# A change to a kernel

A Trainium2 kernel in raw Bass. Each change is traced through the code before it is run; then its result is given, and at the end why.

## The inputs

From the reference program:

~~~python
kernel_name = 'mk_recurrent_d1_jaxref_r4_b4a310'
~~~

The reference program's inputs, by name, type and shape:

~~~text
L0_attn_x: float32 [8, 512, 512]
L0_attn_Wq: float32 [512, 512]
L0_attn_Wk: float32 [512, 512]
L0_attn_Wv: float32 [512, 512]
L0_attn_Wo: float32 [512, 512]
L0_ffn_w_fc: float32 [2048, 512]
L0_ffn_w_proj: float32 [512, 2048]
~~~

## The kernel

This version passes the check below. Parts that the changes do not touch are left out, as marked.

~~~python
from contextlib import ExitStack
import concourse.bass as bass
from concourse import mybir
F32 = mybir.dt.float32
F16 = mybir.dt.float16
BF16 = mybir.dt.bfloat16
ALU = mybir.AluOpType
ACT = mybir.ActivationFunctionType
AX_X = mybir.AxisListType.X
P = 128
NB, S, D = 8, 512, 512
H, DK = 16, 32
NF = DK // 2
F = 4 * D
NT = S // P
ND = D // P
FC = F // P
HS = P // NF
GH = P // DK
NG = H // GH
KS = 3 * DK
SPLITS = 3
KM = KS + SPLITS
INV_GROW = 4096.0
# ... lines 25 to 30 stand in the diff
ROUNDS += [r for h in range(0, H, 4) for r in ((0, h, 4), (1, h, 2), (1, h + 2, 2))]
NR = len(ROUNDS)
SHORT = [r for r in range(NR) if ROUNDS[r][0] == 0]
LONG = [r for r in range(NR) if ROUNDS[r][0] > 0]
SUM_LAG = 2
UP_BANKS = (1, 0, 2)
# ... lines 37 to 42 left out
NSQ = len(SQ_SLOTS)
# ... lines 44 to 47 left out
N_ABS = 8
# ... lines 49 to 56 left out
LAST_BANKS = (3, 4, 5, 0)
DOWN_PER_HEAD = 4
DOWN_BEFORE_MAXIMA = DOWN_BESIDE_SCORES + 8
X_BANKS = (3, 4, 5, 2)
def program(nc, x, w_q, w_k, w_v, w_o, w_fc, w_proj, rope_cos, rope_sin, out, norm_row):
    with ExitStack() as ctx:
        def sb(name, shape, dt):
            return ctx.enter_context(nc.sbuf_tensor(name, shape, dt))
        def sem(name):
            return ctx.enter_context(nc.semaphore(name))
        qkT = sb("qkT", [P, 2, 2, ND, 2, 2, P], F16)
        voT = sb("voT", [P, 2, 2, ND, D], F16)
        fcT = sb("fcT", [P, ND, F], F16)
        projT = sb("projT", [P, FC, D], F16)
# ... lines 71 to 78 left out
        xr_buf = sb("xr_buf", [P, NT, D], F32)
        x_sb = xr_buf[:]
        rope_sum = xr_buf[:].rearrange("p (a b) t -> p a b t", a=2)
        xh_buf = sb("xh_buf", [P, NT, D], F32)
        xhat = xh_buf[:]
        xT = sb("xT", [P, 2, ND, S], F16)
# ... lines 85 to 104 left out
        v_sb = sb("v_sb", [P, NT, D], F32)
        ctxT = sb("ctxT", [P, 2, NG, S], F16)
        gate = sb("gate", [P, NT, D], F32)
        resid = sb("resid", [P, 2, D], F32)
        w_rowsum = sb("w_rowsum", [P, D], F16)
        ident16 = sb("ident16", [P, P], F16)
        ident32 = sb("ident32", [P, P], F32)
        mask_q = sb("mask_q", [P, P], BF16)
        selector = sb("selector", [SPLITS * H, H, DK], F16)
        ones32 = sb("ones32", [P, 1], F32)
# ... lines 115 to 121 left out
        w_part = ffn[:].rearrange("p k t -> p (k t)")[:, 0:2 * N_ABS]
        w_all = sb("w_all", [P, 6], F32)
        scl = sb("scl", [P, 20], F32)
        raw_attn = [gate[:], ctxT[:].rearrange("p a b t -> p (a b t)").bitcast(F32).rearrange("p (a t) -> p a t", a=ND),
                    v_sb[:], xhat]
        raw_fc = stacks[:].rearrange("p a h t -> p (a h t)").bitcast(F32).rearrange("p (c d) -> p c d", c=FC)
# ... lines 128 to 135 stand in the diff
        st_region = [banks[:, 0:3, :].rearrange("p b c -> p (b c)"), banks[:, 3:6, :].rearrange("p b c -> p (b c)")]
        w_dma = [sem(f"w_dma{i}") for i in range(6)]
        tab_dma, ones_dma = sem("tab_dma"), sem("ones_dma")
        consts = sem("consts")
        w_max_ready, w_max_all = sem("w_max_ready"), sem("w_max_all")
# ... lines 141 to 149 stand in the diff
        resid_dma = [sem("resid_dma0"), sem("resid_dma1")]
        stack_dma = [sem("stack_dma0"), sem("stack_dma1")]
        bn_ready, mv_ready, ln_step = sem("bn_ready"), sem("mv_ready"), sem("ln_step")
        xhat_ready, row_dma, rows_dma = sem("xhat_ready"), sem("row_dma"), sem("rows_dma")
        xT_ps, xhi_ready, xlo_ready = sem("xT_ps"), sem("xhi_ready"), sem("xlo_ready")
        rope_row_ready = sem("rope_row_ready")
        qk_ps, rope_prod_ready, rope_sum_ready = sem("qk_ps"), sem("rope_prod_ready"), sem("rope_sum_ready")
# ... lines 157 to 168 left out
        selector_step = sem("selector_step")
        maxT_ps, maxT_ready = sem("maxT_ps"), sem("maxT_ready")
        sums_read, ffn_step, var_ready, rstd_ready = sem("sums_read"), sem("ffn_step"), sem("var_ready"), sem("rstd_ready")
        ln_ready = sem("ln_ready")
        centred, tanh_ready, gate_ready = sem("centred"), sem("tanh_ready"), sem("gate_ready")
        st_ps, probs_ready, probs_masked, pv_ps = sem("st_ps"), sem("probs_ready"), sem("probs_masked"), sem("pv_ps")
# ... lines 175 to 181 stand in the diff
        n_first = len(units)
        units += [("fc", o) for o in range(0, FC, 2)]
        units += [("proj", o, f) for o in (0, 2, 1, 3) for f in range(0, 4, 2)]
        n_tern = len(units) - n_first
        units += [("attn", 3, o) for o in range(ND)]
        n_units = len(units)
# ... lines 188 to 207 stand in the diff
            return raw_proj[:, unit[1], unit[2] * 512:(unit[2] + 2) * 512]
        block = ctx.enter_context(nc.Block())
        @block.sync
        def _(sp):
            def load_weight(raw, w, n):
                sp.dma_start(raw, w.rearrange("(c p) d -> p c d", p=P)).then_inc(w_dma[n], 16)
# ... lines 214 to 238 left out
            def body(b, first=False, last=False):
# ... lines 240 to 245 left out
                for pair in range(4):
# ... lines 247 to 249 left out
                    if pair % 2 == 0 and first:
                        sp.wait_ge(w_unit_ready, n_first + FC // 4 * (1 + pair // 2))
# ... lines 252 to 256 left out
                    for third, part in enumerate(order):
                        for half in range(2):
                            row = third * DK + half * NF
                            sp.dma_start(stack[row:row + NF, heads, :], split_buf[:, pair % 2, 2 * part + half, :]
# ... lines 261 to 285 left out
            sp.wait_ge(out_dma, NB * NT * 16)
        @block.tensor
        def _(pe):
            pe.wait_ge(consts, 1)
            def turn_weights(first, end):
# ... lines 291 to 300 stand in the diff
                    mm.then_inc(w_turned, 1)
            def spread_largest(k, m, bank):
                pe.wait_ge(w_max_ready, k + 1)
# ... lines 304 to 310 stand in the diff
                for f in range(FC):
                    mm = pe.matmul(banks[:, 7, :], ones16[:], projT[:, f, :], start=(f == 0), stop=(f == FC - 1))
                mm.then_inc(rowsum_ps, 1)
            def three_products(out_ap, hi_lo, n, key):
                for c in range(n):
                    for k, (a, r) in enumerate(((0, 0), (0, 1), (1, 0))):
                        lhs, rhs = hi_lo(a, r, c)
                        mm = pe.matmul(out_ap, lhs, rhs, start=(c == 0 and k == 0), stop=(c == n - 1 and k == 2))
                return mm
            def out_projection(b):
                for t in range(NT):
# ... lines 322 to 325 left out
                    three_products(banks[:, 6 + t % 2, :],
                                   lambda a, r, c: (ctxT[:, a, c, t * P:(t + 1) * P], voT[:, 1, r, c, :]),
                                   NG, "o").then_inc(wo_ps, 1)
            def turn_tokens(b, t, first=False):
# ... lines 330 to 334 left out
                for c in range(ND):
                    mm = pe.transpose(banks[:, X_BANKS[t], c * P:(c + 1) * P], xhat[:, t, c * P:(c + 1) * P], ident32[:])
                mm.then_inc(xT_ps, 1)
            def last_out_products(b, t, groups):
                for c in groups:
                    for k, (a, r) in enumerate(((0, 0), (0, 1), (1, 0))):
                        mm = pe.matmul(banks[:, LAST_BANKS[t], :], ctxT[:, a, c, t * P:(t + 1) * P], voT[:, 1, r, c, :],
                                       start=(c == 0 and k == 0), stop=(c == NG - 1 and k == 2))
                return mm
# ... lines 344 to 350 left out
            def body(b, first=False, last=False):
                for t in range(NT):
                    pe.wait_ge(xlo_ready, b * NT + t + 1)
                    if t == 0 and first:
                        pe.wait_ge(w_kept, ND)
# ... lines 356 to 359 left out
                    three_products(banks[:, t % 2, :],
                                   lambda a, r, c: (xT[:, a, c, t * P:(t + 1) * P], voT[:, 0, r, c, :]),
                                   ND, "v").then_inc(v_ps, 1)
# ... lines 363 to 366 left out
                for pair in range(4):
                    if pair >= 2:
                        pe.wait_ge(rope_prod_ready, b * 16 + 4 * (pair - 2) + 4)
                    if first:
                        pe.wait_ge(w_kept, ND + 2 * pair + 2)
                    for half in range(2):
                        three_products(banks[:, 2 + 2 * (pair % 2) + half, :],
                                       lambda a, r, c: (qkT[:, pair // 2, r, c, pair % 2, half, :], xT[:, a, c, :]),
# ... lines 375 to 386 stand in the diff
                    out_projection(b - 1)
                def score_round(r):
                    i, h0, n = ROUNDS[r]
                    if S_BANKS[r % NSB] in UP_BANKS and r < NSB:
                        pe.wait_ge(sq_ready, b * FC + UP_END[S_BANKS[r % NSB]])
                    if r == 0:
                        for s in stack_dma:
                            pe.wait_ge(s, (b + 1) * 192)
                        pe.wait_ge(rope_prod_ready, b * 16 + 16)
# ... lines 396 to 400 left out
                    bank = banks[:, S_BANKS[r % NSB], 0:n * keys]
# ... lines 402 to 406 left out
                    else:
                        diagonal = bank.rearrange("p (h k) -> p h k", h=n)[:, :, i * P:keys]
                        mask = mask_q[:].unsqueeze(1).broadcast_to([P, n, P])
                    pe.matmul(diagonal, ident16[:], mask, start=False, stop=True).then_inc(s_ps, 1)
                for f in range(FC):
                    if f < 2:
                        pe.wait_ge(v_ready, b * NT + 3 + f)
                    elif f < NUB:
                        pe.wait_ge(rope_prod_ready, b * 16 + 12)
                    else:
# ... lines 417 to 424 stand in the diff
                                           start=(c == 0 and part == 0), stop=(c == ND - 1 and part == 1))
# ... lines 426 to 431 stand in the diff
                    for t in range(NT):
                        if t == 0:
                            if not first:
                                pe.wait_ge(scaled_ready, b * NT)
                            pe.wait_ge(sq_ready, b * FC + FC - 2)
# ... lines 437 to 443 left out
                        for f, part in order:
# ... lines 445 to 448 left out
                            if t < NT - 1:
                                pe.matmul(banks[:, 0, t:t + 1], lhs, ones16[:, 0:1], **ends)
                            mm = pe.matmul(banks[:, 6 + t % 2, :], lhs, projT[:, f, :], **ends)
                            if ends["stop"]:
                                mm.then_inc(down_ps, 1)
# ... lines 454 to 469 left out
                for i in range(NT):
                    mm = pe.transpose(banks16[0:SPLITS * H, 1, i * P:(i + 1) * P],
                                      max_parts[:, i].rearrange("p s h -> p (s h)"), ident16[:])
                mm.then_inc(maxT_ps, 1)
                for f in range(FC):
                    for part in range(2):
                        pe.matmul(banks[:, 0, NT - 1:NT], hid[:, part, f, S - P:S], ones16[:, 0:1],
                                  start=(f == 0 and part == 0), stop=(f == FC - 1 and part == 1))
                pe.wait_ge(sq_added, b * (FC - 1) + FC - 1)
                for t in range(NT):
                    mm = pe.matmul(banks[:, 0, NT + t:NT + t + 1], sq_sum[:, t * P:(t + 1) * P], ones32[:], start=True, stop=True)
                mm.then_inc(sq_ps, 1)
# ... lines 482 to 486 left out
                def scores(h):
# ... lines 488 to 496 left out
                    for j in (0, 1, 3, 2):
                        at, n = KEY_COLS[j], S - j * P
                        mm = pe.matmul(ps[:, at:at + n], k_stack[0:KM, h, j * P:(j + 1) * P], q_stack[0:KM, h, j * P:S],
                                       start=True, stop=True)
                    mm.then_inc(st_ps, 1)
                def turn_inverses():
                    pe.wait_ge(inv_split, b + 1)
                    pe.wait_ge(centred, b * NT + NT - 1)
                    for i in range(NT):
                        mm = pe.transpose(banks16[0:SPLITS * H, 6, i * P:(i + 1) * P],
                                          inv_parts[:, i].rearrange("p s h -> p (s h)"), ident16[:])
                    mm.then_inc(invT_ps, 1)
                def weigh(g, j):
# ... lines 510 to 518 left out
                    if j == 1:
                        if g == 0:
                            pe.wait_ge(centred, b * NT + NT)
                        pe.matmul(banks[:, 7, :], selector[:, GH * g:GH * (g + 1), :].rearrange("p h d -> p (h d)"), invT,
                                  start=True, stop=True).then_inc(spread_ps, 1)
                    at, n = KEY_COLS[j], S - j * P
                    for k in range(GH):
                        head = GH * g + k
                        mm = pe.matmul(banks[k * DK:(k + 1) * DK, 6, j * P:S], v_sb[:, j, head * DK:(head + 1) * DK],
                                       probs[:, g % 2, k, at:at + n], start=(j == 0), stop=(j == NT - 1),
                                       tile_position=(0, k * DK))
                    if j == NT - 1:
                        mm.then_inc(pv_ps, 1)
# ... lines 532 to 556 left out
            turn_weights(0, ND)
# ... lines 558 to 562 left out
                body(b)
            body(NB - 1, last=True)
            last_out_projection(NB - 1)
        @block.scalar
        def _(act):
            def keep_weights(u):
# ... lines 569 to 582 stand in the diff
                    if m >= 2:
                        mm = nc.scalar.copy(voT[:, m - 2, :, :, o * P:(o + 1) * P], src)
                    for part, half in [(p, h) for p in range(2) for h in range(2)] if m < 2 else []:
                        part_src = src[:, part].rearrange("p c (h f two) -> p c f h two", h=GH, two=2)[:, :, :, :, half]
                        dst = qkT[:, m, part, :, o // 2, half, :].rearrange("p c (f h) -> p c f h", h=HS)
                        mm = nc.scalar.copy(dst[:, :, :, GH * (o % 2):GH * (o % 2) + GH], part_src)
                mm.then_inc(w_kept, 1)
            def sum_magnitudes(k):
                width = F * D // P // N_ABS
                if k == 0:
                    act.wait_ge(w_dma[5], 16)
                else:
# ... lines 595 to 606 stand in the diff
                                     bias=ln[:, 7, t:t + 1]).then_inc(xhat_ready, 1)
            def split_tokens(b):
                for t in range(NT):
                    act.wait_ge(xT_ps, b * NT + t + 1)
                    nc.scalar.copy(xT[:, 0, :, t * P:(t + 1) * P],
                                   banks[:, X_BANKS[t], :].rearrange("p (c n) -> p c n", c=ND)).then_inc(xhi_ready, 1)
            for t in range(NT):
                normalise(0, t)
            for u in range(ND):
                keep_weights(u)
            split_tokens(0)
            def body(b, first=False, last=False):
                for t in range(NT):
                    act.wait_ge(v_ps, b * NT + t + 1)
                    nc.scalar.activation(v_sb[:, t, :], banks[:, t % 2, :], ACT.Copy, scale=norm_c[:, t:t + 1]).then_inc(v_ready, 1)
                    for u in TURNS_AFTER_V[t] if first else []:
# ... lines 623 to 642 stand in the diff
                            act.wait_ge(stack_dma[pair % 2], b * 192 + 96)
# ... lines 644 to 649 stand in the diff
                    if b == 1 and f == 0:
                        act.wait_ge(w_unit_ready, n_units)
                    if f > NSQ:
                        act.wait_ge(sq_added, b * (FC - 1) + f - NSQ)
                    dst = sq_sum[:] if f == 0 else squares[f % NSQ]
                    nc.scalar.activation(dst, banks[:, UP_BANKS[f % NUB], :], ACT.Square, scale=col(INV_G)).then_inc(sq_ready, 1)
                for f in range(FC):
# ... lines 657 to 671 stand in the diff
                square(FC - 1)
                if first:
                    act.wait_ge(rowsum_ps, 1)
                    nc.scalar.copy(w_rowsum[:], banks[:, 7, :]).then_inc(rowsum_kept, 1)
                for r, (i, h0, n) in enumerate(ROUNDS):
                    keys = (i + 1) * P
                    if r in SHORT:
                        act.wait_ge(shifted, b * len(SHORT) + SHORT.index(r) + 1)
                        block = banks[:, S_BANKS[r % NSB], 0:n * keys]
                        nc.scalar.activation(block, block, ACT.Exp, scale=col(EXP_SCALE)).then_inc(short_exp, 1)
                    else:
# ... lines 683 to 686 left out
                        for k in range(n):
                            block = banks[:, S_BANKS[r % NSB], k * keys:(k + 1) * keys]
                            mm = nc.scalar.activation(block, block, ACT.Exp, scale=col(EXP_SCALE),
                                                      bias=exp_bias[:, i, h0 + k:h0 + k + 1],
                                                      accum_out=row_sum[:, i, h0 + k:h0 + k + 1])
                        mm.then_inc(sum_ready, 1)
                    if r in KEEP_DOWN:
                        t = KEEP_DOWN.index(r)
                        act.wait_ge(down_ps, b * NT + t + 1)
                        nc.scalar.copy(gate[:, t, :], banks[:, 6 + t % 2, :]).then_inc(down_kept, 1)
                def split_context(g):
                    act.wait_ge(ctx_ready, b * NG + g + 1)
                    nc.scalar.copy(ctxT[:, 0, g, :], ctx_f32[:, g % 2, :]).then_inc(ctx_hi, 1)
                for h in range(H):
# ... lines 701 to 706 left out
                    nc.scalar.activation(probs[:, g % 2, h % GH, :], st_region[(h + 1) % 2][:, 0:PROBS], ACT.Exp,
                                         scale=col(EXP_SCALE)).then_inc(probs_ready, 1)
# ... lines 709 to 713 left out
                for t in range(NT):
                    act.wait_ge(centred, b * NT + NT)
                    nc.scalar.activation(tanh_sb[:, t, :], gate[:, t, :], ACT.Tanh,
                                         scale=gate_scale[:, 0, t:t + 1]).then_inc(tanh_ready, 1)
# ... lines 718 to 723 left out
        def _(dve):
            def largest(m):
                dve.wait_ge(w_dma[m], 16)
                nc.vector.tensor_reduce(w_all[:, m:m + 1], raw_attn[m].rearrange("p c d -> p (c d)"), AX_X, ALU.max,
# ... lines 728 to 731 left out
            def split_weights(u):
                _, m, o = units[u]
                if 4 <= u:
                    dve.wait_ge(w_turned, u - 3)
                nc.vector.tensor_scalar(ring(u)[:, 0, :], raw_attn[m][:, o, :], col(INV + m), None, ALU.mult).then_inc(w_hi_ready, 1)
                dve.wait_ge(w_hi_ready, u + 1 if u < n_first else u + 1 - n_tern)
                nc.vector.scalar_tensor_tensor(ring(u)[:, 1, :], raw_attn[m][:, o, :], col(INV + m), ring(u)[:, 0, :],
                                               ALU.mult, ALU.subtract).then_inc(w_unit_ready, 1)
            def total_magnitudes(m):
                if m == 0:
                    dve.wait_ge(w_abs_dve, N_ABS)
                else:
                    dve.wait_ge(w_abs_part, N_ABS)
                nc.vector.tensor_reduce(w_all[:, 4 + m:5 + m], w_part[:, N_ABS * m:N_ABS * (m + 1)], AX_X, ALU.add).then_inc(w_abs_ready, 1)
            def ffn_scales(m):
                def step(k, ins):
                    ins.then_inc(ffn_scl_step, 1)
# ... lines 749 to 769 stand in the diff
                attn_step(at + 1, nc.vector.tensor_reduce(col(m), banks[:, bank, 0:P], AX_X, ALU.max))
                attn_step(at + 2, nc.vector.tensor_scalar(col(m), col(m), floor, None, ALU.max))
                attn_step(at + 3, nc.vector.reciprocal(col(INV + m), col(m)))
            def out_weights():
                largest(3)
                scale_of(3, 3, 6, 1e-30)
                attn_step(14, nc.vector.tensor_tensor(col(SVO), col(S_V), col(S_O), ALU.mult))
                nc.vector.tensor_scalar(gate_scale[:, 1, :], gate_scale[:, 0, :], col(SVO), None, ALU.mult).then_inc(ffn_step, 1)
                dve.wait_ge(ffn_step, 7)
                for u in ou:
                    split_weights(u)
            def absolute_sum(k):
                width = F * D // P // N_ABS
# ... lines 783 to 788 stand in the diff
                scale_of(0, 2, 1, 1e-30)
                scale_of(1, 0, 2, 1e-12)
                for u in range(ND):
                    split_weights(u)
                largest(1)
                split_tokens(0)
                scale_of(2, 1, 1, 1e-12)
# ... lines 796 to 802 stand in the diff
                attn_step(10, nc.vector.scalar_tensor_tensor(col(EXP_SCALE), col(S_Q), DK ** -0.5 / ROPE_SHRINK ** 2, col(S_K),
# ... lines 804 to 810 stand in the diff
                if t == 0:
                    dve.wait_ge(x_dma, b * 16 + 16)
                nc.vector.bn_stats(bn[:, t, :], x_sb[:, t, :]).then_inc(bn_ready, 1)
            def join_statistics(b):
                dve.wait_ge(bn_ready, b * NT + NT)
# ... lines 816 to 821 left out
            def split_parts(parts, value, factor, ready, count, done):
                def step(k, ins):
                    ins.then_inc(ready, 1)
                    dve.wait_ge(ready, count + k)
                step(1, nc.vector.tensor_scalar(parts[:, :, 0, :], value, factor, None, ALU.mult))
                step(2, nc.vector.scalar_tensor_tensor(part_rest[:], value, factor, parts[:, :, 0, :], ALU.mult, ALU.subtract))
                step(3, nc.vector.tensor_copy(parts[:, :, 1, :], part_rest[:]))
                nc.vector.tensor_tensor(parts[:, :, 2, :], part_rest[:], parts[:, :, 1, :], ALU.subtract).then_inc(done, 1)
            def scale_by_gate(b, sums, final=False):
# ... lines 831 to 833 left out
                for t in range(NT):
                    dve.wait_ge(wo_ps, b * NT + t + 1)
                    nc.vector.scalar_tensor_tensor(result[:, t, :], banks[:, LAST_BANKS[t] if final else 6 + t % 2, :],
                                                   gate_scale[:, 1, t:t + 1], gate[:, t, :], ALU.mult, ALU.mult).then_inc(scaled_ready, 1)
                    if final and t:
                        dve.wait_ge(last_x_dma, 16)
                        dve.wait_ge(scaled_ready, b * NT + t + 1)
                        nc.vector.tensor_tensor(result[:, t, :], result[:, t, :], xhat[:, t, :], ALU.add).then_inc(last_ready, 1)
            def normalise(b):
                dve.wait_ge(ln_ready, b + 1)
                for t in range(NT):
                    nc.vector.tensor_scalar(xhat[:, t, :], x_sb[:, t, :], ln[:, 6, t:t + 1], ln[:, 7, t:t + 1],
                                            ALU.mult, ALU.add).then_inc(xhat_ready, 1)
            def split_tokens(b):
                for t in range(NT):
                    dve.wait_ge(xhi_ready, b * NT + t + 1)
                    tile = xT[:, :, :, t * P:(t + 1) * P]
                    nc.vector.tensor_tensor(tile[:, 1], banks[:, X_BANKS[t], :].rearrange("p (c n) -> p c n", c=ND), tile[:, 0],
                                            ALU.subtract).then_inc(xlo_ready, 1)
            def rope_rows(b):
                dve.wait_ge(rows_dma, b * 16 + 16)
                for k in (1, 0):
                    nc.vector.tensor_tensor(rope_row[:, k, :], norm_rows, rope_tab[:, k, :], ALU.mult).then_inc(rope_row_ready, 1)
            def body(b, first=False, last=False):
# ... lines 858 to 860 left out
                for pair in range(4):
# ... lines 862 to 866 left out
                    for k, (half, table) in enumerate(((0, 0), (1, 1), (0, 1), (1, 0))):
                        nc.vector.tensor_tensor(rope_prods[:, k, :], banks[:, 2 + 2 * (pair % 2) + half, :], rope_row[:, table, :],
                                                ALU.mult).then_inc(rope_prod_ready, 1)
                    if pair >= 2:
                        dve.wait_ge(rot_lo_ready, b * 8 + 2 * (pair - 2) + 2)
                    dve.wait_ge(rope_prod_ready, b * 16 + 4 * pair + 4)
                    for half, op in enumerate((ALU.subtract, ALU.add)):
                        nc.vector.tensor_tensor(rope_sum[:, pair % 2, half, :], rope_prods[:, 2 * half, :], rope_prods[:, 2 * half + 1, :],
                                                op).then_inc(rope_sum_ready, 1)
                    if pair == 0 and first:
                        ffn_scales(0)
                    if pair == 3 and first:
# ... lines 879 to 885 stand in the diff
                    i, h0, n = ROUNDS[r]
                    return banks[:, S_BANKS[r % NSB], 0:n * (i + 1) * P].rearrange("p (h k) -> p h k", h=n)
                def maxima(r):
                    i, h0, n = ROUNDS[r]
                    dve.wait_ge(s_ps, b * NR + r + 1)
                    nc.vector.tensor_reduce(row_max[:, i, h0:h0 + n], scores_of(r), AX_X, ALU.max).then_inc(max_ready, 1)
                    if 1 <= r <= BIAS_DVE:
                        bi, bh, bn_ = ROUNDS[r - 1]
                        dve.wait_ge(max_ready, b * NR + r)
                        nc.vector.tensor_scalar(exp_bias[:, bi, bh:bh + bn_], row_max[:, bi, bh:bh + bn_], col(EXP_SCALE), -1.0,
                                                ALU.mult, ALU.mult).then_inc(exp_bias_dve, 1)
                    if r in SHORT:
                        dve.wait_ge(max_ready, b * NR + r + 1)
                        nc.vector.tensor_tensor(scores_of(r), scores_of(r),
                                                row_max[:, i, h0:h0 + n].unsqueeze(2).broadcast_to([P, n, P]),
                                                ALU.subtract).then_inc(shifted, 1)
                    if r - SUM_LAG in SHORT:
                        i, h0, n = ROUNDS[r - SUM_LAG]
                        dve.wait_ge(short_exp, b * len(SHORT) + SHORT.index(r - SUM_LAG) + 1)
                        nc.vector.tensor_reduce(row_sum[:, i, h0:h0 + n], scores_of(r - SUM_LAG), AX_X, ALU.add).then_inc(short_summed, 1)
                for f in range(FC):
                    if f % (FC // 2) == 0 and first:
                        dve.wait_ge(w_unit_ready, n_first + n_tern - (0 if f else n_tern // 4))
                    dve.wait_ge(gelu_ready, b * FC + f + 1)
                    up = banks[:, UP_BANKS[f % NUB], :]
                    nc.vector.tensor_scalar(hid[:, 0, f, :], up, col(INV_G), None, ALU.mult).then_inc(hid_hi_ready, 1)
                    dve.wait_ge(hid_hi_ready, b * FC + f + 1)
# ... lines 913 to 919 stand in the diff
                        join_statistics(b + 1)
                    if f >= FC - EARLY:
                        maxima(f - (FC - EARLY))
                for r in range(EARLY, NR):
                    maxima(r)
# ... lines 925 to 936 left out
                nc.vector.tensor_scalar(ffn[:, 0:2, :].rearrange("p k t -> p (k t)"), banks[:, 0, 0:2 * NT], 1.0 / F, None,
                                        ALU.mult).then_inc(sums_read, 1)
                dve.wait_ge(sums_read, b + 1)
                n_step = 7
                def step(k, ins):
                    ins.then_inc(ffn_step, 1)
                    dve.wait_ge(ffn_step, b * n_step + k)
                step(1, nc.vector.tensor_tensor(msq, mean, mean, ALU.mult))
                step(2, nc.vector.tensor_tensor(var, ex2, msq, ALU.subtract))
                nc.vector.tensor_scalar(var_eps, var, col(BIT_EPS_G), None, ALU.add).then_inc(var_ready, 1)
                step(3, nc.vector.tensor_scalar(neg_mean, mean, -1.0, None, ALU.mult))
                step(4, nc.vector.reciprocal(var_inv, var))
                step(5, nc.vector.tensor_tensor(nan_if_0, var, var_inv, ALU.mult))
                dve.wait_ge(rstd_ready, b + 1)
                step(6, nc.vector.scalar_tensor_tensor(gate_scale[:, 0, :], rstd, col(HALF_GP), nan_if_0, ALU.mult, ALU.mult))
                if not first:
                    step(7, nc.vector.tensor_scalar(gate_scale[:, 1, :], gate_scale[:, 0, :], col(SVO), None, ALU.mult))
# ... lines 954 to 956 left out
                nc.vector.reciprocal(row_sum[:], row_sum[:]).then_inc(inv_ready, 1)
                dve.wait_ge(inv_ready, b + 1)
                split_parts(inv_parts, row_sum[:], INV_GROW, inv_step, b * 3, inv_split)
                for t in range(NT):
# ... lines 961 to 967 left out
                    nc.vector.scalar_tensor_tensor(gate[:, t, :], w_rowsum[:], neg_mean[:, t:t + 1],
                                                   gate[:, t, :] if t < 2 else banks[:, 6 + t % 2, :],
                                                   ALU.mult, ALU.add).then_inc(centred, 1)
                def finish_context(g):
# ... lines 972 to 976 left out
                    nc.vector.tensor_copy(inv_spread, banks[:, 7, :]).then_inc(spread_kept, 1)
                    dve.wait_ge(spread_kept, b * NG + g + 1)
                    dve.wait_ge(pv_ps, b * NG + g + 1)
                    nc.vector.tensor_tensor(ctx_f32[:, g % 2, :], banks[:, 6, :], inv_spread, ALU.mult).then_inc(ctx_ready, 1)
                def finish_gate(t):
                    dve.wait_ge(tanh_ready, b * NT + t + 1)
                    nc.vector.scalar_tensor_tensor(gate[:, t, :], tanh_sb[:, t, :], 1.0, gate[:, t, :],
                                                   ALU.add, ALU.mult).then_inc(gate_ready, 1)
# ... lines 985 to 1000 left out
        def _(pool):
            nc.gpsimd.memset(ones32[:], 1.0)
            nc.gpsimd.memset(ones16[:], 1.0)
            nc.gpsimd.memset(ident16[:], 0.0)
            nc.gpsimd.memset(ident32[:], 0.0)
# ... lines 1006 to 1009 left out
            for ident in (ident16, ident32):
# ... lines 1011 to 1018 left out
            def normalise(b, first=False):
                mean, var = mean_var[:, :, 0], mean_var[:, :, 1]
                a1, r1, sq, v2, a2, r2, rr, shift = (ln[:, k, :] for k in range(8))
                def step(k, ins):
                    ins.then_inc(ln_step, 1)
                    pool.wait_ge(ln_step, b * LN_STEPS + 1 + k)
# ... lines 1025 to 1028 left out
                step(1, nc.gpsimd.tensor_scalar(a1, var, LN_EPS, None, ALU.add))
                step(2, nc.gpsimd.tensor_tensor(r1, a1, minus_half[:], ALU.pow))
                step(3, nc.gpsimd.tensor_tensor(sq, r1, r1, ALU.mult))
                step(4, nc.gpsimd.tensor_tensor(v2, sq, var, ALU.mult))
                step(5, nc.gpsimd.tensor_scalar(a2, v2, BIT_EPS, None, ALU.add))
                step(6, nc.gpsimd.tensor_tensor(r2, a2, minus_half[:], ALU.pow))
                step(7, nc.gpsimd.tensor_tensor(rr, r1, r2, ALU.mult))
                step(8, nc.gpsimd.tensor_tensor(shift, mean, rr, ALU.mult))
                step(9, nc.gpsimd.tensor_tensor(norm_c[:], a2, r2, ALU.mult))
                nc.gpsimd.tensor_scalar(shift, shift, -1.0, None, ALU.mult).then_inc(ln_ready, 1)
            def add_x(b, t):
                pool.wait_ge(resid_dma[t % 2], b * 32 + 16 * (t // 2) + 16)
                pool.wait_ge(scaled_ready, b * NT + t + 1)
                nc.gpsimd.tensor_tensor(result[:, t, :], result[:, t, :], resid[:, t % 2, :], ALU.add).then_inc(result_ready, 1)
            def body(b, first=False, last=False):
                for pair in range(4):
                    for half in range(2):
                        pool.wait_ge(rot_hi_ready, b * 8 + 2 * pair + half + 1)
                        nc.gpsimd.tensor_tensor(split_buf[:, pair % 2, 2 + half, :], rope_sum[:, pair % 2, half, :],
                                                split_buf[:, pair % 2, half, :], ALU.subtract).then_inc(rot_lo_ready, 1)
# ... lines 1049 to 1051 left out
                for f in range(1, FC):
# ... lines 1053 to 1055 left out
                    nc.gpsimd.tensor_tensor(sq_sum[:], sq_sum[:], squares[f % NSQ], ALU.add).then_inc(sq_added, 1)
                    if f in RESIDUAL_AFTER and not first:
                        add_x(b - 1, RESIDUAL_AFTER[f])
                for r in LONG[BIAS_DVE:]:
                    i, h0, n = ROUNDS[r]
                    pool.wait_ge(max_ready, b * NR + r + 1)
                    nc.gpsimd.tensor_scalar(exp_bias[:, i, h0:h0 + n], row_max[:, i, h0:h0 + n], col(EXP_SCALE), -1.0, ALU.mult, ALU.mult
# ... lines 1063 to 1075 left out
                def split_context(g):
                    pool.wait_ge(ctx_hi, b * NG + g + 1)
                    nc.gpsimd.tensor_tensor(ctxT[:, 1, g, :], ctx_f32[:, g % 2, :], ctxT[:, 0, g, :], ALU.subtract).then_inc(ctx_lo, 1)
# ... lines 1079 to 1093 left out
            nc.gpsimd.tensor_tensor(result[:, 0, :], result[:, 0, :], xhat[:, 0, :], ALU.add).then_inc(result_ready, 1)
# ... lines 1095 to 1100 left out
def kernel(**inputs):
# ... lines 1102 to 1112 left out
    args.append(nc.dram_tensor("out_0_dram", (NB, S, D), F32, kind="ExternalOutput").ap())
# ... lines 1114 to 1117 left out
~~~

## The check

Each version is built for the chip and then run in the instruction-level simulator with its race detector on. The run must end, and the outputs must be finite and agree with the reference within bounds. A version can fail by a data race, a semaphore race, a deadlock, NaN or inf, wrong values, a read of memory that it has not written, or a refusal by the build. The simulator fills memory that was never written with NaN and refuses most reads of bytes that still belong to an earlier tile.

## Change 1, to the kernel above

~~~diff
--- before.py
+++ after.py
@@ -25,6 +25,7 @@
 ROPE_SHRINK = 1.0 / 16
 LN_EPS, BIT_EPS = 1e-5, 1e-6
 MASKED = -1e30
+LIFT = 1.5 * 2 ** 23
 KEY_COLS = [0, 512, 1024, 896]
 PROBS = 1280
 ROUNDS = [(i, h, 1) for i in (3, 2) for h in range(H)]
@@ -128,8 +129,8 @@
         raw_proj = arena_f[:, 0:8192].rearrange("p (c d) -> p c d", c=ND)
         rings = [split_buf[:].rearrange("p a (b s) t -> p (a b) s t", s=2),
                  arena_f[:, 0:2048].bitcast(F16).rearrange("p (b s t) -> p b s t", b=4, s=2)]
-        soft_below = gate[:].rearrange("p (s a) t -> p s (a t)", s=2)
-        soft_both = ctxT[:].rearrange("p a b t -> p (a b t)").bitcast(F32).rearrange("p (s c) -> p s c", s=2)
+        rounded = [gate[:].rearrange("p (s a) t -> p s (a t)", s=2),
+                   ctxT[:].rearrange("p a b t -> p (a b t)").bitcast(F32).rearrange("p (s c) -> p s c", s=2)]
         magnitudes = resid[:].rearrange("p a t -> p (a t)")
         banks = ctx.enter_context(nc.psum_tensor("banks", [P, 8, 512], F32))
         banks16 = banks[:].rearrange("p b c -> p (b c)").bitcast(F16).rearrange("p (b c) -> p b c", b=8)
@@ -141,9 +142,8 @@
         w_abs_part, w_abs_dve, w_abs_ready, w_abs_all = sem("w_abs_part"), sem("w_abs_dve"), sem("w_abs_ready"), sem("w_abs_all")
         attn_scl_step, ffn_scl_step = sem("attn_scl_step"), sem("ffn_scl_step")
         w_hi_ready, w_unit_ready = sem("w_hi_ready"), sem("w_unit_ready")
-        w_soft = sem("w_soft")
         w_turned, w_kept = sem("w_turned"), sem("w_kept")
-        thresholds = sem("thresholds")
+        divisors = sem("divisors")
         rowsum_ps, rowsum_kept = sem("rowsum_ps"), sem("rowsum_kept")
         x_dma, out_dma, max_dma = sem("x_dma"), sem("out_dma"), sem("max_dma")
         last_x_dma, last_ready = sem("last_x_dma"), sem("last_ready")
@@ -175,7 +175,7 @@
         spread_ps, spread_kept, ctx_ready = sem("spread_ps"), sem("spread_kept"), sem("ctx_ready")
         ctx_hi, ctx_lo = sem("ctx_hi"), sem("ctx_lo")
         S_Q, S_K, S_V, S_O, INV, EXP_SCALE, SVO = 0, 1, 2, 3, 4, 8, 9
-        G_FC, G_PROJ, INV_G, THR, MTHR, BIT_EPS_G, HALF_GP = 10, 11, 12, 13, 15, 17, 18
+        G_FC, G_PROJ, INV_G, DIV, INV_DIV, BIT_EPS_G, HALF_GP, MINUS_LIFT = 10, 11, 12, 13, 15, 17, 18, 19
         def col(c):
             return scl[:, c:c + 1]
         units = [("attn", m, o) for m in (2, 0, 1) for o in range(ND)]
@@ -188,20 +188,25 @@
         fu = [n_first + k for k in range(n_tern)]
         ou = [n_first + n_tern + k for k in range(ND)]
         TURNS_AFTER_V = [[], [4], [5], [6, 7]]
-        TURNS_AFTER_QK = [[8, 9], [10, 11], [], [], fu[0:1], fu[1:2], fu[2:3], fu[3:4]]
-        TURNS_IN_UP = {1: fu[4:12], 4: fu[12:13], 6: fu[13:14], 8: fu[14:15], 10: fu[15:16]}
-        MADE_AFTER_ROPE = [fu[0:1], fu[1:4], [], fu[4:12]]
-        MADE_AFTER_UP = {1: fu[12:13], 3: fu[13:14], 5: fu[14:15], 7: fu[15:16]}
+        TURNS_AFTER_QK = [[8, 9], [10, 11], [], [], fu[0:2], fu[2:3], fu[3:4], fu[4:5]]
+        TURNS_IN_UP = {0: fu[5:7], 1: fu[7:8], 2: fu[8:10], 3: fu[10:11], 4: fu[11:12], 6: fu[12:13], 7: fu[13:14], 8: fu[14:15], 9: fu[15:16]}
+        MADE_AFTER_ROPE = [fu[0:2], fu[2:5], fu[5:8], fu[8:12]]
+        MADE_AFTER_UP = {3: fu[12:13], 4: fu[13:14], 5: fu[14:15], 6: fu[15:16]}
+        PROJ_SUMS_BEFORE_ROPE = [(), (0, 1, 2), (3, 4), ()]
+        KEPT_BEFORE_ROPE = [[], fu[0:2], fu[2:5], []]
+        KEPT_IN_UP = {0: fu[5:7], 1: fu[7:8], 2: fu[8:10], 3: fu[10:11], 4: fu[11:12], 6: fu[12:13], 7: fu[13:14], 8: fu[14:15], 9: fu[15:16]}
         OUT_TURNS_AFTER_QK = [[], ou[0:1], ou[1:2], ou[2:3], ou[3:4], [], [], []]
         OUT_KEPT_BEFORE_ROPE = [ou[0:1], ou[1:3], ou[3:4], []]
         def turn_bank(u):
             if u < 3:
                 return (6, 7, 0)[u]
             if n_first <= u < n_first + n_tern:
-                return 3 if u - n_first > 4 and u % 2 else 6
+                return 6 if u % 2 == n_first % 2 else 0 if u < n_first + 4 else 3
             return 6 + (u + 1) % 2
         def ring(u):
             return rings[u >= n_first][:, u % 4]
+        def rounded_unit(u):
+            return rounded[u // 2 % 2][:, u % 2, :]
         def raw_part(unit):
             if unit[0] == "fc":
                 return raw_fc[:, unit[1]:unit[1] + 2, :].rearrange("p o d -> p (o d)")
@@ -291,10 +296,12 @@
                 for u in range(first, end):
                     pe.wait_ge(w_unit_ready, u + 1)
                     if u >= 3:
-                        pe.wait_ge(w_kept, u - 2 if u < 5 else u - 1 if u < n_first or turn_bank(u) != turn_bank(u - 1) else u)
+                        pe.wait_ge(w_kept, u - 2 if u < 5 else u if u == n_first else u - 1)
+                    if u == n_first + 5:
+                        pe.wait_ge(rope_prod_ready, 16)
                     for k in range(8 if n_first <= u < n_first + n_tern else 0):
                         mm = pe.transpose(banks[:, turn_bank(u) + k // 4, (k % 4) * P:(k % 4 + 1) * P],
-                                          soft_both[:, u % 2, k * P:(k + 1) * P], ident32[:])
+                                          rounded_unit(u)[:, k * P:(k + 1) * P], ident32[:])
                     for k in range(8 if u < n_first or u >= n_first + n_tern else 0):
                         mm = pe.transpose(banks16[:, turn_bank(u), k * P:(k + 1) * P],
                                           ring(u)[:, k // 4, (k % 4) * P:(k % 4 + 1) * P], ident16[:])
@@ -304,7 +311,7 @@
                 pe.matmul(banks[:, bank, 0:P], w_all[:, m:m + 1].broadcast_to([P, P]), ident32[:], start=True, stop=True).then_inc(w_max_all, 1)
             def add_magnitudes(m):
                 pe.wait_ge(w_abs_ready, m + 1)
-                pe.matmul(banks[:, 0, m:m + 1], ones32[:].broadcast_to([P, P]), w_all[:, 4 + m:5 + m], start=True, stop=True
+                pe.matmul(banks[:, 5 * m, 0:1], ones32[:].broadcast_to([P, P]), w_all[:, 4 + m:5 + m], start=True, stop=True
                           ).then_inc(w_abs_all, 1)
             def ternary_row_sums():
                 pe.wait_ge(w_kept, n_first + n_tern)
@@ -375,12 +382,10 @@
                                        ND, "qk").then_inc(qk_ps, 1)
                         for u in TURNS_AFTER_QK[2 * pair + half] if first else []:
                             turn_weights(u, u + 1)
-                        if first and (pair, half) == (0, 1):
+                        if first and (pair, half) == (1, 0):
                             add_magnitudes(0)
                         for u in OUT_TURNS_AFTER_QK[2 * pair + half] if b == 1 else []:
                             turn_weights(u, u + 1)
-                if first:
-                    add_magnitudes(1)
                 if b == 1:
                     pe.wait_ge(w_kept, n_units)
                 if not first:
@@ -417,8 +422,6 @@
                         pe.wait_ge(sq_ready, b * FC + f - NUB + 1)
                     if first:
                         pe.wait_ge(w_kept, n_first + f // 2 + 1)
-                    if first and f == 1:
-                        pe.wait_ge(ffn_scl_step, 5)
                     for c in range(ND):
                         for part in range(2):
                             mm = pe.matmul(banks[:, UP_BANKS[f % NUB], :], fcT[:, c, f * P:(f + 1) * P], xT[:, part, c, :],
@@ -426,6 +429,8 @@
                     mm.then_inc(fc_ps, 1)
                     for u in TURNS_IN_UP.get(f, []) if first else []:
                         turn_weights(u, u + 1)
+                    if first and f == 0:
+                        add_magnitudes(1)
                     if f >= FC - EARLY:
                         score_round(f - (FC - EARLY))
                 def down():
@@ -569,14 +574,14 @@
                 unit = units[u]
                 act.wait_ge(w_turned, u + 1)
                 if unit[0] != "attn":
-                    both = banks[:, turn_bank(u):turn_bank(u) + 2, :].rearrange("p b c -> p (b c)")
+                    lifted = banks[:, turn_bank(u):turn_bank(u) + 2, :].rearrange("p b c -> p (b c)")
                 if unit[0] == "fc":
                     dst = fcT[:, :, unit[1] * P:(unit[1] + 2) * P].rearrange("p c (o n) -> p o c n", o=2)
-                    mm = nc.scalar.activation(dst, both.rearrange("p (o c n) -> p o c n", o=2, c=ND), ACT.Sign, bias=col(MTHR))
+                    mm = nc.scalar.activation(dst, lifted.rearrange("p (o c n) -> p o c n", o=2, c=ND), ACT.Sign, bias=col(MINUS_LIFT))
                 elif unit[0] == "proj":
                     _, o, f = unit
-                    mm = nc.scalar.activation(projT[:, 4 * f:4 * f + 8, o * P:(o + 1) * P], both.rearrange("p (f n) -> p f n", f=8),
-                                              ACT.Sign, bias=col(MTHR + 1))
+                    mm = nc.scalar.activation(projT[:, 4 * f:4 * f + 8, o * P:(o + 1) * P], lifted.rearrange("p (f n) -> p f n", f=8),
+                                              ACT.Sign, bias=col(MINUS_LIFT))
                 else:
                     _, m, o = unit
                     src = banks16[:, turn_bank(u), :].rearrange("p (s c n) -> p s c n", s=2, c=ND)
@@ -595,12 +600,6 @@
                     act.wait_ge(w_abs_part, k)
                 nc.scalar.activation(magnitudes, raw_proj.rearrange("p c d -> p (c d)")[:, k * width:(k + 1) * width], ACT.Abs,
                                      accum_out=w_part[:, N_ABS + k:N_ABS + k + 1]).then_inc(w_abs_part, 1)
-            def below_softly(u):
-                k, m = u - n_first, int(units[u][0] == "proj")
-                act.wait_ge(thresholds, m + 1)
-                if k >= 2:
-                    act.wait_ge(w_unit_ready, u - 1)
-                nc.scalar.activation(soft_below[:, u % 2, :], raw_part(units[u]), ACT.Relu, scale=-1.0, bias=col(MTHR + m)).then_inc(w_soft, 1)
             def normalise(b, t):
                 act.wait_ge(ln_ready, b + 1)
                 nc.scalar.activation(xhat[:, t, :], x_sb[:, t, :], ACT.Identity, scale=ln[:, 6, t:t + 1],
@@ -623,20 +622,7 @@
                         keep_weights(u)
                 for u in range(2 * ND, 3 * ND) if first else []:
                     keep_weights(u)
-                for pair in range(4):
-                    if first and pair == 1:
-                        for u in fu[0:2]:
-                            below_softly(u)
-                        for k in range(2):
-                            sum_magnitudes(k)
-                    if first and pair == 2:
-                        for u in fu[0:4]:
-                            below_softly(u + 2)
-                            keep_weights(u)
-                        for k in range(2, N_ABS):
-                            sum_magnitudes(k)
-                    for u in OUT_KEPT_BEFORE_ROPE[pair] if b == 1 else []:
-                        keep_weights(u)
+                def split_rotated(pair):
                     for half in range(2):
                         act.wait_ge(rope_sum_ready, b * 8 + 2 * pair + half + 1)
                         if half == 0 and pair >= 2:
@@ -644,6 +630,17 @@
                         if half == 0 and pair == 0 and not first:
                             act.wait_ge(ctx_lo, b * NG)
                         nc.scalar.copy(split_buf[:, pair % 2, half, :], rope_sum[:, pair % 2, half, :]).then_inc(rot_hi_ready, 1)
+                for pair in range(3 if first else 4):
+                    for k in PROJ_SUMS_BEFORE_ROPE[pair] if first else []:
+                        sum_magnitudes(k)
+                    for n, u in enumerate(KEPT_BEFORE_ROPE[pair] if first else []):
+                        keep_weights(u)
+                        if pair == 2 and n == 1:
+                            for k in range(5, N_ABS):
+                                sum_magnitudes(k)
+                    for u in OUT_KEPT_BEFORE_ROPE[pair] if b == 1 else []:
+                        keep_weights(u)
+                    split_rotated(pair)
                 nc.scalar.preload_act_table(ACT.Gelu)
                 def square(f):
                     act.wait_ge(hid_lo_ready, b * FC + f + 1)
@@ -657,15 +654,10 @@
                     act.wait_ge(fc_ps, b * FC + f + 1)
                     up = banks[:, UP_BANKS[f % NUB], :]
                     nc.scalar.activation(up, up, ACT.Gelu, scale=col(G_FC)).then_inc(gelu_ready, 1)
+                    for u in KEPT_IN_UP.get(f, []) if first else []:
+                        keep_weights(u)
                     if first and f == 0:
-                        for u in fu[4:12]:
-                            below_softly(u + 2)
-                            keep_weights(u)
-                    if first and f in (4, 6, 8, 10):
-                        u = fu[12 + (f - 4) // 2]
-                        if f < 8:
-                            below_softly(u + 2)
-                        keep_weights(u)
+                        split_rotated(3)
                     if f >= 1:
                         square(f - 1)
                 nc.scalar.preload_act_table(ACT.Exp)
@@ -749,21 +741,21 @@
                     dve.wait_ge(ffn_scl_step, 4 * m + k)
                 dve.wait_ge(w_abs_all, m + 1)
                 gamma = col(G_FC + m)
-                step(1, nc.vector.tensor_scalar(gamma, banks[:, 0, m:m + 1], 1.0 / (F * D), None, ALU.mult))
-                step(2, nc.vector.tensor_scalar(col(THR + m), gamma, BIT_EPS, 0.5, ALU.add, ALU.mult))
+                step(1, nc.vector.tensor_scalar(gamma, banks[:, 5 * m, 0:1], 1.0 / (F * D), None, ALU.mult))
+                step(2, nc.vector.tensor_scalar(col(DIV + m), gamma, BIT_EPS, None, ALU.add))
                 if m == 0:
                     step(3, nc.vector.reciprocal(col(INV_G), gamma))
                     step(4, nc.vector.scalar_tensor_tensor(col(BIT_EPS_G), col(INV_G), BIT_EPS, col(INV_G), ALU.mult, ALU.mult))
                 else:
                     step(3, nc.vector.tensor_scalar(col(HALF_GP), gamma, 0.5, None, ALU.mult))
-                nc.vector.tensor_scalar(col(MTHR + m), col(THR + m), -1.0, None, ALU.mult).then_inc(thresholds, 1)
-                dve.wait_ge(thresholds, m + 1)
-            def ternary(u):
+                nc.vector.reciprocal(col(INV_DIV + m), col(DIV + m)).then_inc(divisors, 1)
+                dve.wait_ge(divisors, m + 1)
+            def round_weights(u):
                 k, m = u - n_first, int(units[u][0] == "proj")
-                dve.wait_ge(w_soft, k + 1)
-                dve.wait_ge(w_turned, u - 1 if k >= 2 else n_first)
-                nc.vector.scalar_tensor_tensor(soft_both[:, u % 2, :], raw_part(units[u]), col(THR + m), soft_below[:, u % 2, :],
-                                               ALU.max, ALU.subtract).then_inc(w_unit_ready, 1)
+                if k >= 4:
+                    dve.wait_ge(w_turned, u - 3)
+                nc.vector.tensor_scalar(rounded_unit(u), raw_part(units[u]), col(INV_DIV + m), LIFT,
+                                        ALU.mult, ALU.add).then_inc(w_unit_ready, 1)
             def scale_of(k, m, bank, floor):
                 at = 3 * k + (k == 3)
                 dve.wait_ge(w_max_all, k + 1)
@@ -783,6 +775,7 @@
                 nc.vector.tensor_reduce(w_part[:, k:k + 1], raw_fc.rearrange("p c d -> p (c d)")[:, k * width:(k + 1) * width],
                                         AX_X, ALU.add, apply_absolute_value=True).then_inc(w_abs_dve, 1)
             def first_weights():
+                nc.vector.memset(col(MINUS_LIFT), -LIFT)
                 statistics(0)
                 largest(2)
                 largest(0)
@@ -796,7 +789,7 @@
                 for u in range(ND, 3 * ND - 2):
                     split_weights(u)
                 dve.wait_ge(w_dma[4], 16)
-                for k in range(N_ABS // 2):
+                for k in range(N_ABS - 2):
                     absolute_sum(k)
                 for u in range(3 * ND - 2, 3 * ND):
                     split_weights(u)
@@ -804,7 +797,7 @@
                                                              ALU.mult, ALU.mult))
                 dve.wait_ge(tab_dma, 32)
                 rope_rows(0)
-                for k in range(N_ABS // 2, N_ABS):
+                for k in range(N_ABS - 2, N_ABS):
                     absolute_sum(k)
                 total_magnitudes(0)
             def token_statistics(b, t):
@@ -879,7 +872,7 @@
                         total_magnitudes(1)
                         ffn_scales(1)
                     for u in MADE_AFTER_ROPE[pair] if first else []:
-                        ternary(u)
+                        round_weights(u)
                 if not first:
                     scale_by_gate(b - 1, b * 8 + 8)
                 def scores_of(r):
@@ -913,7 +906,7 @@
                     nc.vector.scalar_tensor_tensor(hid[:, 1, f, :], up, col(INV_G), hid[:, 0, f, :],
                                                    ALU.mult, ALU.subtract).then_inc(hid_lo_ready, 1)
                     for u in MADE_AFTER_UP.get(f, []) if first else []:
-                        ternary(u)
+                        round_weights(u)
                     if f in STATS_AFTER and not first and not last:
                         token_statistics(b + 1, STATS_AFTER.index(f))
                     if f == FC - EARLY - 1 and not first and not last:
~~~

### Trace

**Step 1. The hunks in order.**
- `LIFT = 1.5 * 2 ** 23` is added.
- `soft_below`/`soft_both` become `rounded`, two views over the gate and ctxT bytes.
- Semaphores `w_soft` and `thresholds` go; `divisors` comes.
- THR/MTHR columns 13 to 16 become DIV/INV_DIV; column 19 becomes MINUS_LIFT.
- The turn, make and keep schedules change. `turn_bank` now uses pairs 6-7, 0-1 and 3-4.
- `turn_weights` gets new `w_kept` counts and a `rope_prod_ready` wait at unit 17.
- `add_magnitudes(m)` writes bank 5*m, and both calls move.
- PE's wait on `ffn_scl_step` at f == 1 goes.
- `keep_weights` uses Sign with bias MINUS_LIFT.
- `below_softly` goes. ACT's pair loop stops at 3 when first, and `split_rotated(3)` moves after the first Gelu.
- DVE: reciprocal divisors, `round_weights`, a memset, and a 6/2 split of the absolute sums.

**Step 2. Unit numbers.** `units` starts with 12 attn units, so `n_first` = 12. The fc units are 12..19, the proj units 20..27, and `ou` is 28..31. For ternary units, even u gives banks 6-7, u = 13 and 15 give banks 0-1, and odd u from 17 gives banks 3-4. `w_kept` is incremented once per unit in order, so `w_kept >= n` means units 0..n-1 are kept.

**Step 3. Arithmetic.** DVE writes w*INV_DIV + LIFT. At 1.5*2^23 an fp32 step is 1, so the addition rounds to an integer. ACT takes Sign(value - LIFT), which gives -1, 0 or 1. Column 19 fits `scl` [P, 20], and its writer is the memset at the start of `first_weights`. ACT's first use follows `w_turned` 13, which follows DVE's `w_unit_ready` 13. The values hold.

**Step 4. Slots of `rounded`.** `rounded[u // 2 % 2][:, u % 2]` has four slots. Unit 16 reuses unit 12's slot and waits `w_turned >= 13`; unit 23 waits for 20; unit 27 waits for 24. Each means that unit u-4 is turned. The old contents, raw_attn[0] and raw_attn[1], were read by DVE's own earlier splits. No fault here.

**Step 5. Does removing w_soft or thresholds strand a wait?** `below_softly` and `ternary` held the outside waits and both are gone. DVE's wait is now on `divisors`, m + 1, one increment per call. Nothing is stranded.

**Step 6. add_magnitudes.** m = 0 writes bank 0 after qk (1,0). That point needed `w_kept >= 8`, so ACT is past its V reads. DVE reads it in `ffn_scales(0)` before rounding unit 12. Turn 13 overwrites bank 0 only after `w_unit_ready >= 14`. m = 1 writes bank 5 after turn 17, which waited `rope_prod_ready >= 16`, so pair 3's products have left bank 5. The removed `ffn_scl_step` wait guarded bank 0 against the read for m = 1, which now uses bank 5. Both placements are ordered.

**Step 7. Can the schedule deadlock?**
- PE turns 12, 13 at (2,0), 14 at (2,1), 15 at (3,0), 16 at (3,1), 17 and 18 at f = 0, 19 at f = 1, 20 and 21 at f = 2.
- DVE rounds 12, 13 after pair 0, 14..16 after pair 1, 17..19 after pair 2, 20..23 after pair 3.
- ACT keeps 12, 13 before pair 1's split, 14, 15, sums 5..7, then 16 before pair 2's split.
- Turn 18 needs `w_kept >= 17`, which ACT gives before the Gelu.
- `ffn_scales(1)` needs add_magnitudes(1), which needs turns 17 and 18; both were rounded after pair 2.
- Unit 23 needs turn 19 at f = 1, which needs unit 17 kept, by ACT after Gelu 0.
- DVE's first up trip needs `w_unit_ready >= 24`, which its own rounding supplies.
- At f = 2, turn 21 needs unit 19 kept, after Gelu 1; f = 3 needs square(0). The last, unit 27, is made at f = 6 and turned at f = 9.

The order is free of a cycle.

**Step 8. Banks 0-1 for units 13 and 15 against the other users.** Turn 15 waits `w_kept >= 14`, so unit 13 is kept first. The next writers are the up products: `UP_BANKS = (1, 0, 2)`, so f = 0 writes bank 1 with `start` true. Is unit 15 out of bank 1 by then?
- Unit 15 has k = 4..7 transposed into `turn_bank(u) + k // 4` = bank 1. ACT reads banks 0 and 1 in `keep_weights(15)`, whose increment takes `w_kept` to 16.
- After turn 15, PE does qk (3,1), then turn 16. Its wait is `u if u == n_first else u - 1` = 15, which covers units 0..14 only. Its `w_unit_ready >= 17` comes from DVE after pair 1.
- Between the pair loop and f = 0, when first, nothing else waits: the old `if first: add_magnitudes(1)` is gone, and the rest is for b == 1 or not first.
- At f = 0 the waits are `v_ready >= 3` and `w_kept, n_first + f // 2 + 1` = 13.
- `w_kept >= 16` is first demanded by turn 17, which is issued after the f = 0 products.

**Step 9. Any indirect order?** After keep 15, ACT increments `w_abs_part` in sums 5..7, `w_kept` for unit 16 and `rot_hi_ready` for pair 2. PE waits on none of these, nor on anything derived from them, before f = 0. `rope_prod_ready >= 16` and `w_abs_ready >= 2` both come after the f = 0 products. So the matmul into bank 1 and ACT's read of bank 1 are unordered. The Trainium skill's PSUM page says a TensorE write and a ScalarE read of one bank and quadrant must be kept apart by a semaphore. qk (3,1) and turn 16 give ACT time, but supply no order.

**Step 10. Does f = 1 have the same gap?** It writes bank 0 after turn 17 waited for 16, so it is ordered. In the earlier version ternary turns used only banks 3-4 and 6-7, so bank 1 had no such reader.

**Step 11. Remaining places.** Stack DMA waits `w_unit_ready` 16 and 20, reached after DVE pairs 1 and 2, when the overwritten raw_fc chunks have been read. `split_rotated(3)` follows Gelu 0, which needs only `fc_ps` 1. Part of the score bank schedule is left out and is not judged.

**Step 12. Weighing.** Arithmetic, slots and progress hold. The fault is PE's f = 0 write to bank 1 in the first body, with only `w_kept >= 15` behind it while unit 15 needs 16. The order is missing on every schedule, so the race detector is expected to report it; without that report the timing would probably give right values.

Verdict before the run: it fails with a data race (chance of passing: 8 in 100).

### Result

The version failed with a data race.

~~~text
PsumBankConflict: PSUM bank conflict (core 0): PE WRITE(banks) and the earlier Activation READ(banks) both use PSUM bank 1, partitions 0-31, and nothing orders them: the earlier instruction is Activation instruction #61 and engine PE is only synchronized with Activation instructions through #60.
Prior Instruction I-8781 : ACT Activation wait:S[w_turned]>=16 out=[dt.float16@fcT_set+768:[[8192, 128], [128, 2], [2048, 4], [1, 128]]] in=[dt.float32@banks_set:[[4096, 128], [1, 1024]], dt.float32@scl_set+19:[[20, 128], [1, 1]], 1, 0] func=ActivationFunctionType.Sign  update:S[w_kept]++1
Current Instruction I-851 :  PE Matmult wait:S[w_kept]>=13 out=[dt.float32@banks_set+512:[[4096, 128], [1, 512]]] in=[dt.float16@xT_set:[[4096, 128], [1, 512]], dt.float16@fcT_set:[[8192, 128], [1, 128]]] start_tensor_calc=True stop_tensor_calc=False tile_size=(128, 128) tile_position=(0, 0) 
~~~

## Trying a fix

Steps 8 and 9 found this: the bank 1 write I-851, behind `w_kept` >= 13, is the f = 0 product; I-8781, behind `w_turned` >= 16, is unit 15's keep. The new `turn_bank` caused it. PE must see `w_kept` 16 before f = 0.

~~~diff
--- before.py
+++ after.py
@@ -422,5 +422,5 @@
                         pe.wait_ge(sq_ready, b * FC + f - NUB + 1)
                     if first:
-                        pe.wait_ge(w_kept, n_first + f // 2 + 1)
+                        pe.wait_ge(w_kept, n_first + max(4, f // 2 + 1))
                     for c in range(ND):
                         for part in range(2):
~~~

At f = 0 the wait becomes 16, so unit 15's read of banks 0 and 1 ends first; from f = 6 the counts are unchanged. Turn 15 is already issued at (3,0), and ACT keeps unit 15 before pair 2's split without needing an up product, so no cycle arises. Turns into banks 3-4 and 6-7 already wait for the preceding unit there. A second fault in left-out aliases, such as the square slots beside the later `split_rotated(3)`, remains the main risk. Chance of passing: 82 in 100.

The patched version passed the check.

The pass confirms that the ordered f = 0 write removes the reported race; the patched version was not run on a chip. The patch cures the fault. From f = 1 to f = 5 the raised count adds no order, since turn 17 has already waited for 16. Given up is the overlap of the f = 0 product with unit 15's keep; the new schedule stays. The printed lines show no other place to mend.

## Why change 1 failed

The rule that decides the case, from the Trainium skill's PSUM page, is that two engines on one bank and quadrant need an order. Before the change, the bank choice kept ternary reads off the banks of the up products. On a chip an overlap raises `PSUM_COLLISION` and corrupts the read, and a late read would find up products in bank 1 in place of unit 15's lifted weights. Whether they overlap in time there is not run.

The trace in hindsight. The trace's verdict was right, by the right cause; steps 8 and 9 decided it. The patched version's pass supports steps 3 to 7 in the simulator: the rounding arithmetic, the four slots, the `add_magnitudes` placement and the absence of a deadlock. Step 12's remark that timing would probably give right values is not run. Step 11 left part of the score bank schedule open because its lines are left out; the patched version passed with it.

To carry over. When staging tiles move to a PSUM bank that a later phase writes, check that some wait before that phase's first write to the bank, direct or through another engine, covers the last access to it by any other engine. A wait that covers the data the write needs need not cover the bank it overwrites.
